# A change to a kernel

A Trainium2 kernel in raw Bass. Each change is traced through the code before it is run; then its result is given, and at the end why.

## The inputs

From the reference program:

~~~python
kernel_name = 'mk_cond_resid_d2_seqx_r8_5a005d'
~~~

The reference program's inputs, by name, type and shape:

~~~text
x: float32 [16, 128, 256]
cond_2048: float32 [16, 256]
L0_cond_W_ih: float32 [256, 768]
L0_cond_W_hh: float32 [256, 768]
L0_cond_b_ih: float32 [768]
L0_cond_b_hh: float32 [768]
L1_cond_ada_w: float32 [256, 1536]
L1_cond_ada_b: float32 [1536]
L1_cond_qkv_w: float32 [256, 6144]
L1_cond_qkv_b: float32 [6144]
L1_cond_out_w: float32 [2048, 256]
L1_cond_out_b: float32 [256]
L1_cond_ffn_w1: float32 [256, 1024]
L1_cond_ffn_b1: float32 [1024]
L1_cond_ffn_w2: float32 [1024, 256]
L1_cond_ffn_b2: float32 [256]
~~~

## The kernel

This version passes the check below. Parts that the changes do not touch are left out, as marked.

~~~python
import concourse.bass as bass
from concourse import mybir
from contextlib import ExitStack
import math
P = 128
B, T, D = 16, 128, 256
KD = D // P
GATES = 3 * D
GM = GATES // P
H, DH = 16, 128
INNER = H * DH
MLP = 4 * D
FM = MLP // P
ADA = 6 * D // P
QUAD = 4
NG = B // QUAD
N = QUAD * T
BS = 8
NBL = T // BS
# ... lines 20 to 22 left out
SCALE = DH ** -0.5
CH = 1536
PIECE = CH // 3
# ... lines 26 to 33 stand in the diff
NB = B2 + KD
SH1, SC1, G1, SH2, SC2, G2 = (i * KD for i in range(6))
def build(nc, x, cond, W_ih, W_hh, b_ih, b_hh, ada_w, ada_b, qkv_w, qkv_b, out_w, out_b,
# ... lines 37 to 40 left out
    with ctx:
        def sb(name, shape, dt=f32, scope=ctx):
            return scope.enter_context(nc.sbuf_tensor(name, shape, dt))
        def sem(name):
            return ctx.enter_context(nc.semaphore(name))
        ident = sb("ident", [P, P])
# ... lines 47 to 49 left out
        bT = sb("bT", [P, NB])
        ada = sb("ada", [P, ADA, B])
        gbo = sb("gbo", [P, KD, B])
        gb2 = sb("gb2", [P, KD, B])
        xr = sb("xr", [P, KD, B, T])
        y_hi = sb("y_hi", [P, KD, B, T], f16)
        y_lo = sb("y_lo", [P, KD, B, T], f16)
        nhalf = sb("nhalf", [P, 8])
# ... lines 58 to 88 left out
        natb = sb("natb", [P, D], f32, gru)
        stb = sb("stb", [P, 6], f32, gru)
        lb = sb("lb", [P, 8], f32, gru)
        xnb = sb("xnb", [P, D], f32, gru)
# ... lines 93 to 111 stand in the diff
        kT_lo = sb("kT_lo", [P, N], f16)
        v_hi = sb("v_hi", [P, 2, N], f16)
        v_lo = sb("v_lo", [P, 2, N], f16)
        pT_hi = sb("pT_hi", [P, N], f16)
        pT_lo = sb("pT_lo", [P, N], f16)
        aT_hi = sb("aT_hi", [P, N], f16)
        aT_lo = sb("aT_lo", [P, N], f16)
        prob = sb("prob", [P, QUAD, T])
        pn = sb("pn", [P, 2, QUAD, T])
        mx = sb("mx", [P, QUAD])
        nmx = sb("nmx", [P, QUAD])
        den = sb("den", [P, QUAD])
        rden = sb("rden", [P, QUAD])
        gated = sb("gated", [P, KD, QUAD, T])
        hf = sb("hf", [P, 2, N])
        hid_hi = sb("hid_hi", [P, 2, N], f16)
        hid_lo = sb("hid_lo", [P, 2, N], f16)
        yT = sb("yT", [P, KD, QUAD, T])
        ynat = sb("ynat", [P, 2, D])
        bank = [ctx.enter_context(nc.psum_tensor(f"bank{i}", [P, 512], f32)) for i in range(8)]
        AT_O = KD * 3 * INNER
        AT_1 = AT_O + H * D
        AT_2 = AT_1 + KD * MLP
        wq_hi, wq_lo = (w[:, 0:AT_O].rearrange("p (k c) -> p k c", k=KD) for w in (w_hi, w_lo))
        wo_hi, wo_lo = (w[:, AT_O:AT_1] for w in (w_hi, w_lo))
        w1_hi, w1_lo = (w[:, AT_1:AT_2].rearrange("p (k c) -> p k c", k=KD) for w in (w_hi, w_lo))
        w2_hi, w2_lo = (w[:, AT_2:WCOLS].rearrange("p (m c) -> p m c", m=FM) for w in (w_hi, w_lo))
        def sems(names):
            return [sem(n) for n in names.split()]
        stage_in = sems("stage_in0 stage_in1")
        (rows_in, gatew_in, x_in, adaw_in, ident0, ident_ok, const_ok, small_T, small_sb, cond_ok, zeros_ok,
         wg_hi, wg_lo, ada_mm, ada_add, ada_ok, bx_a, bx_b, bx_c, bx_ok, bn_a, bn_ok, chunk_hi, chunk_lo) = sems(
             "rows_in gatew_in x_in adaw_in ident0 ident_ok const_ok small_T small_sb cond_ok zeros_ok "
             "wg_hi wg_lo ada_mm ada_add ada_ok bx_a bx_b bx_c bx_ok bn_a bn_ok chunk_hi chunk_lo")
        (r_mm, hn_mm, z_mm, r_ok, z_ok, oz_ok, n_ok, npre_ok, u_ok, hhi_ok, h32_ok, hlo_ok) = sems(
            "r_mm hn_mm z_mm r_ok z_ok oz_ok n_ok npre_ok u_ok hhi_ok h32_ok hlo_ok")
        xt_T, xt_32, xt_hi, xt_lo, rz_mm, nb_mm, rz_hi, nb_hi, rz_lo, nb_lo = sems(
# ... lines 149 to 156 stand in the diff
             "p_h p_l a_h a_l o_gated o_res")
        (f_up, f_gelu, f_hi, f_lo, f_down, f_gated, f_sum, f_out, y_T, y_nat) = sems(
            "f_up f_gelu f_hi f_lo f_down f_gated f_sum f_out y_T y_nat")
        y_out = sems("y_out0 y_out1")
        block = ctx.enter_context(nc.Block())
        qkv_v = qkv_w.rearrange("(k p) c -> p k c", p=P)
        wo_v = out_w.rearrange("(h p) d -> p h d", p=P)
        w1_v = f1_w.rearrange("(k p) c -> p k c", p=P)
        w2_v = f2_w.rearrange("(m p) d -> p m d", p=P)
        per_k, half, heads = 3 * INNER // CH, CH // 2, CH // D
# ... lines 167 to 170 left out
        chunks += [[(0, wo_v[:, 2 * heads:H, :]), (2 * PIECE, w1_v[:, 0, 0:PIECE])],
# ... lines 172 to 175 left out
        def cols(at, n):
            return slice(at, at + n) if isinstance(at, int) else bass.ds(at, n)
        @block.sync
        def _(sp):
            for at, src, n in ((BI, b_ih, GM), (BH, b_hh, GM), (BA, ada_b, ADA), (BQ, qkv_b, 3 * H), (BO, out_b, KD),
                               (B1, f1_b, FM), (B2, f2_b, KD)):
                sp.dma_start(brow[at:at + n, :], src.rearrange("(n p) -> n p", p=P)).then_inc(rows_in, 16)
            sp.dma_start(crow[:, :], cond).then_inc(rows_in, 16)
            for n, w in enumerate((W_ih, W_hh)):
                sp.dma_start(wg32[:, n, :, :], w.rearrange("(k p) c -> p k c", p=P)).then_inc(gatew_in, 16)
            def load_x(n):
                for t in range(BS):
                    sp.dma_start(xin[t * B:(t + 1) * B, :], x[:, n * BS + t, :]).then_inc(x_in, 16)
            def load_chunk(c):
                if c >= 2:
                    sp.wait_ge(chunk_lo, 3 * (c - 1))
                for at, src in chunks[c]:
                    n = math.prod(src.shape[1:])
                    dst = stage[:, c % 2, at:at + n]
                    sp.dma_start(dst if len(src.shape) == 2 else dst.rearrange("p (a b) -> p a b", a=src.shape[1]),
                                 src).then_inc(stage_in[c % 2], 16)
            load_x(0)
            sp.dma_start(adaw[:, :, :], ada_w.rearrange("(k p) c -> p k c", p=P)).then_inc(adaw_in, 16)
            for c in (0, 1):
                load_chunk(c)
            for n in range(1, NBL):
                sp.wait_ge(xt_T, n)
                load_x(n)
                if 3 <= n <= NC:
                    load_chunk(n - 1)
            with sp.Fori(0, B - 1, 2) as b:
                for u in (0, 1):
                    sp.wait_ge(y_nat, b + u + 1)
                    sp.dma_start(out[b + u], ynat[:, u, :]).then_inc(y_out[u], 16)
            for u in (0, 1):
                sp.wait_ge(y_out[u], 16 * B // 2)
        @block.gpsimd
        def _(pool):
            nc.gpsimd.memset(ident[:, :], 0.0).then_inc(ident0, 1)
            pool.wait_ge(ident0, 1)
            nc.gpsimd.affine_select(out=ident[:, :], in_=ident[:, :], compare_op=ALU.not_equal, fill=1.0, base=0,
                                    pattern=[[-1, P]], channel_multiplier=1).then_inc(ident_ok, 1)
            pool.wait_ge(ident_ok, 1)
            nc.gpsimd.tensor_copy(ident16[:, :], ident[:, :]).then_inc(const_ok, 1)
            nc.gpsimd.memset(nhalf[:, :], -0.5).then_inc(const_ok, 1)
            mul, add, sub = ALU.mult, ALU.add, ALU.subtract
            gtt, gts = nc.gpsimd.tensor_tensor, nc.gpsimd.tensor_scalar
            def x_low(n):
                pool.wait_ge(xt_hi, n + 1)
                pool.wait_ge(xt_32, n + 1)
                gtt(xb_lo[:, :, :], x32[:, n % 2, :, :], xb_hi[:, :, :], sub).then_inc(xt_lo, 1)
# ... lines 227 to 230 left out
            def row_stats(n):
# ... lines 232 to 235 left out
                gtt(lb[:, 2:3], even_m2, odd_m2, add).then_inc(lb_a, 1)
# ... lines 237 to 239 left out
                gts(lb[:, 5:6], lb[:, 2:3], 1.0 / D, EPS, mul, add).then_inc(lb_b, 1)
# ... lines 241 to 243 left out
                gtt(lb[:, 6:7], lb[:, 4:5], lb[:, 5:6], add).then_inc(lb_c, 1)
                pool.wait_ge(lb_c, 2 * n + 2)
                gtt(lb[:, 7:8], lb[:, 6:7], nhalf[:, 0:1], ALU.pow).then_inc(lb_r, 1)
            def y_low(n):
                pool.wait_ge(lb_hi, n + 1)
                at = cols(n * BS, BS)
                gtt(y_lo[:, :, :, at].rearrange("p k b t -> p k t b"),
                    yb[:, :, :].rearrange("p k (t b) -> p k t b", b=B),
                    y_hi[:, :, :, at].rearrange("p k b t -> p k t b"), sub).then_inc(lb_lo, 1)
            def split_chunk(c):
                for i in range(min(3, (WCOLS - c * CH) // PIECE)):
                    at = slice(c * CH + i * PIECE, c * CH + (i + 1) * PIECE)
# ... lines 256 to 258 left out
            pool.wait_ge(const_ok, 2)
            x_low(0)
            for n in range(NBL + 1):
# ... lines 262 to 264 left out
                    keep_rows(n - 1)
                    row_stats(n - 1)
                if 1 <= n <= NC:
# ... lines 268 to 289 stand in the diff
                mm = nc.tensor.matmul
                mm(ps, w[0], a[0], start=start, stop=False, skip_group_check=True)
                mm(ps, w[1], a[0], start=False, stop=False, skip_group_check=True)
                return mm(ps, w[0], a[1], start=False, stop=stop, skip_group_check=True)
            def x_block_T(n):
                pe.wait_ge(x_in, (n + 1) * (16 * BS))
                if not (isinstance(n, int) and n == 0):
# ... lines 297 to 301 left out
            def x_bias(n, rz):
                cut = BS * 2 * GB
                ps, at, last_read = (bank[2], slice(0, cut), rz_lo) if rz else (bank[3], slice(cut, None), nb_lo)
# ... lines 305 to 339 left out
            pe.wait_ge(const_ok, 1)
# ... lines 341 to 358 left out
            def gru_step(r, par, s):
# ... lines 360 to 375 left out
                for m0, out, done in ((0, lambda m: rb[:, m * B:(m + 1) * B], r_mm),
# ... lines 377 to 391 left out
                    mm.then_inc(done, 1)
# ... lines 393 to 419 left out
            with pe.Fori(1, NBL - 2, 2) as r:
                gru_block(r, 1, True, True)
                gru_block(r + 1, 0, True, True)
            gru_block(NBL - 1, 1, True, False)
            rows_T(NBL - 1)
# ... lines 425 to 482 stand in the diff
                    for j in range(QUAD):
                        c = slice(j * T, (j + 1) * T)
                        mm = product(bank[5][:, c], (v_hi[:, u, c], v_lo[:, u, c]), (pT_hi[:, c], pT_lo[:, c]),
# ... lines 486 to 492 stand in the diff
                            mm = product(bank[2][:, j * DH:(j + 1) * DH],
                                         (y_hi[:, k, g * QUAD + j, :], y_lo[:, k, g * QUAD + j, :]),
                                         (wq_hi[:, k, w], wq_lo[:, k, w]), j == 0 and k == 0, k == KD - 1)
# ... lines 496 to 521 stand in the diff
                                     (y_hi[:, k, quad, :], y_lo[:, k, quad, :]), k == 0, k == KD - 1)
# ... lines 523 to 529 stand in the diff
                        mm = product(bank[4 + k][:, :], (w2_hi[:, m - 1, w], w2_lo[:, m - 1, w]),
                                     (hid_hi[:, a, :], hid_lo[:, a, :]), m == 1, m == FM)
                    mm.then_inc(f_down, 1)
# ... lines 533 to 539 stand in the diff
            for m in range(EARLY):
                feed_forward(0, m)
# ... lines 542 to 547 stand in the diff
            for m in range(EARLY, FM + 1):
                feed_forward(NG - 1, m)
            rows_out(NG - 1)
        @block.scalar
        def _(act):
            copy, ident_f = ACT.Copy, ACT.Identity
            def x_full(n, par):
# ... lines 555 to 557 left out
                nc.scalar.activation(x32[:, par, :, :], bank[1][:, 0:D].rearrange("p (k c) -> p k c", k=KD),
                                     copy).then_inc(xt_32, 1)
            def x_high(n):
                act.wait_ge(xt_T, n + 1)
                nc.scalar.activation(xb_hi[:, :, :], bank[1][:, 0:D].rearrange("p (k c) -> p k c", k=KD),
                                     copy).then_inc(xt_hi, 1)
# ... lines 564 to 567 left out
            def nb_high(n, par):
                act.wait_ge(nb_mm, n + 1)
                nc.scalar.activation(gnb[0][:, par, :, :, 1], bank[3][:, 0:BS * GB].rearrange("p (t c) -> p t c", t=BS),
                                     copy).then_inc(nb_hi, 1)
            def rows_full(n):
                act.wait_ge(lb_T, n + 1)
                nc.scalar.activation(natb[:, :], bank[4][:, 0:D], copy).then_inc(lb_nat, 1)
# ... lines 575 to 580 left out
            def piece_high(r, par, i):
                if i == 0:
                    act.wait_ge(stage_in[1 - par], (r + par) * 16)
                nc.scalar.activation(w_hi[:, cols((r - 1) * CH + i * PIECE, PIECE)],
                                     stage[:, 1 - par, i * PIECE:(i + 1) * PIECE], copy).then_inc(chunk_hi, 1)
# ... lines 586 to 588 left out
            nc.scalar.activation(wih_hi[:, :, :], wg32[:, 0, :, :], copy).then_inc(wg_hi, 1)
            x_high(0)
            x_full(0, 0)
            nc.scalar.activation(whh_hi[:, :, :], wg32[:, 1, :, :], copy).then_inc(wg_hi, 1)
# ... lines 593 to 595 left out
            def gru_block(r, par, rows, ahead):
                for s in range(BS):
# ... lines 598 to 602 left out
                    nc.scalar.activation(zz[:, :, 1], bank[7][:, 0:GB], ACT.Sigmoid, scale=-1.0).then_inc(oz_ok, 1)
# ... lines 604 to 621 left out
            with act.Fori(1, NBL - 2, 2) as r:
                gru_block(r, 1, True, True)
                gru_block(r + 1, 0, True, True)
# ... lines 625 to 672 stand in the diff
                        b = g * QUAD + j
# ... lines 674 to 714 stand in the diff
                    feed_forward(g + 1, m)
                rows_out(g)
            for m in range(EARLY, FM):
                feed_forward(NG - 1, m)
            gate_group(NG - 1)
            rows_out(NG - 1)
        @block.vector
        def _(dve):
            tt, ts, stt = nc.vector.tensor_tensor, nc.vector.tensor_scalar, nc.vector.scalar_tensor_tensor
            copy = nc.vector.tensor_copy
# ... lines 725 to 729 left out
            copy(bT[:, :], bank[0][:, 0:NB]).then_inc(small_sb, 1)
            copy(condT[:, :, :], bank[0][:, P:P + GB].rearrange("p (k b) -> p k b", k=KD)).then_inc(cond_ok, 1)
            dve.wait_ge(small_sb, 1)
            tt(bx[:, 0:4], bT[:, BI:BI + 4], bT[:, BH:BH + 4], ALU.add).then_inc(bx_a, 1)
            copy(bx[:, 4:6], bT[:, BI + 4:BI + 6]).then_inc(bx_a, 1)
            copy(bn32[:, :, :, :, :].rearrange("p r t k b -> p (r t) k b"),
                 bT[:, BH + 4:BH + 6].unsqueeze(1).unsqueeze(3).broadcast_to([P, 2 * BS, KD, B])).then_inc(bn_a, 1)
# ... lines 737 to 745 left out
            copy(nb[0], bn).then_inc(bn_ok, 1)
            dve.wait_ge(bx_b, 2)
            copy(bx_hi[:, :], bx32[:, :]).then_inc(bx_c, 1)
            dve.wait_ge(bn_ok, 1)
            tt(nb[1], bn, nb[0], ALU.subtract).then_inc(bn_ok, 1)
            dve.wait_ge(bx_c, 1)
            tt(bx_lo[:, :], bx32[:, :], bx_hi[:, :], ALU.subtract).then_inc(bx_ok, 1)
            dve.wait_ge(cond_ok, 1)
            cond_row = condT[:, :, :].rearrange("p k b -> p (k b)")
            copy(hs[:, 1, BS - 1, :, 1], cond_row).then_inc(zeros_ok, 1)
            copy(h_hi[:, :, 1], cond_row).then_inc(hhi_ok, 1)
            dve.wait_ge(hhi_ok, 1)
            tt(h_lo[:, :], cond_row, h_hi[:, :, 1], ALU.subtract).then_inc(hlo_ok, 1)
            for n, (hi, lo) in enumerate(((wih_hi, wih_lo), (whh_hi, whh_lo))):
                dve.wait_ge(wg_hi, n + 1)
                tt(lo[:, :, :], wg32[:, n, :, :], hi[:, :, :], ALU.subtract).then_inc(wg_lo, 1)
            def modulation():
                dve.wait_ge(ada_mm, 1)
                tt(ada[:, :, :], bank[5][:, 0:ADA * B].rearrange("p (m b) -> p m b", b=B),
                   bT[:, BA:BA + ADA].unsqueeze(2).broadcast_to([P, ADA, B]), ALU.add).then_inc(ada_add, 1)
                dve.wait_ge(ada_add, 1)
                for sc in (SC1, SC2):
                    nc.vector.tensor_scalar_add(ada[:, sc:sc + KD, :], ada[:, sc:sc + KD, :], 1.0).then_inc(ada_ok, 1)
                for dst, gate_tile, bias in ((gbo, G1, BO), (gb2, G2, B2)):
                    tt(dst[:, :, :], ada[:, gate_tile:gate_tile + KD, :],
                       bT[:, bias:bias + KD].unsqueeze(2).broadcast_to([P, KD, B]), ALU.mult).then_inc(ada_ok, 1)
# ... lines 772 to 795 left out
            def modulate(dst, src, tile, op, done, n):
                tt(dst[:, :, :].rearrange("p k (t b) -> p k t b", b=B), src.rearrange("p (k t b) -> p k t b", k=KD, b=B),
                   ada[:, tile:tile + KD, :].unsqueeze(2).broadcast_to([P, KD, BS, B]), op).then_inc(done, 1)
# ... lines 799 to 810 left out
            def gru_block(r, par, rows, ahead):
                for s in range(BS):
# ... lines 813 to 815 left out
                    nc.vector.tensor_tensor_scan(npre[:, :, :].rearrange("p j s -> p (j s)"),
                                                 zr[:, :, :].rearrange("p j s -> p (j s)"), bank[6][:, 0:2 * GB], 0.0,
                                                 ALU.mult, ALU.add).then_inc(npre_ok, 1)
                    dve.wait_ge(z_ok, t1)
                    before = hs[:, 1 - par, BS - 1, :, 1] if s == 0 else hs[:, par, s - 1, :, 1]
                    tt(nu[:, :, 1], zg[:, :], before, ALU.mult).then_inc(u_ok, 1)
# ... lines 822 to 830 left out
                    tt(h_lo[:, :], hs[:, par, s, :, 1], h_hi[:, :, 1], ALU.subtract).then_inc(hlo_ok, 1)
# ... lines 832 to 847 left out
            with dve.Fori(1, NBL - 2, 2) as r:
                gru_block(r, 1, True, True)
                gru_block(r + 1, 0, True, True)
            gru_block(NBL - 1, 1, True, False)
            for k in range(KD):
# ... lines 853 to 896 stand in the diff
                    nc.vector.reduce_max(mx[:, :], bank[3][:, :].rearrange("p (j s) -> p j s", j=QUAD),
# ... lines 898 to 949 stand in the diff
                dve.wait_ge(f_sum, g + 1)
                for k in range(KD):
                    op = tt(yT[:, k, :, :], yT[:, k, :, :], xr[:, k, quad, :], ALU.add)
                op.then_inc(f_out, 1)
            for m in range(EARLY):
                feed_forward(0, m)
# ... lines 956 to 961 stand in the diff
                for m in range(2, EARLY):
                    feed_forward(g + 1, m)
            for m in range(EARLY, FM):
                feed_forward(NG - 1, m)
            sum_group(NG - 1)
# ... lines 967 to 983 left out
~~~

## The check

Each version is built for the chip and then run in the instruction-level simulator with its race detector on. The run must end, and the outputs must be finite and agree with the reference within bounds. A version can fail by a data race, a semaphore race, a deadlock, NaN or inf, wrong values, a read of memory that it has not written, or a refusal by the build. The simulator fills memory that was never written with NaN and refuses most reads of bytes that still belong to an earlier tile.

## Change 1, to the kernel above

~~~diff
--- before.py
+++ after.py
@@ -26,8 +26,10 @@
 WCOLS = (3 * INNER * KD + H * D + KD * MLP + FM * D)
 NC = -(-WCOLS // CH)
 assert NC == NBL - 2
+LAG = 3
 EARLY = 4
 BI, BH, BA, BQ = 0, GM, 2 * GM, 2 * GM + ADA
+BV = BQ + 2 * H
 BO = BQ + 3 * H
 B1 = BO + KD
 B2 = B1 + FM
@@ -93,19 +95,17 @@
         ym = sb("ym", [P, KD, P], f32, gru)
         yb = sb("yb", [P, KD, P], f32, gru)
         gru.close()
-        nat = sb("nat", [P, B, D])
         xr2 = sb("xr2", [P, KD, B, T])
-        st6 = sb("st6", [P, B, 6])
-        part = sb("part", [P, 3, B])
-        mean = sb("mean", [P, B])
-        msq = sb("msq", [P, B])
-        mvar = sb("mvar", [P, B])
-        rstd = sb("rstd", [P, B])
-        veps = sb("veps", [P, B])
-        tin = sb("tin", [P, 2, 2, KD, T])
-        xn = sb("xn", [P, 2, 2, D])
-        yf = sb("yf", [P, 2, 2, KD, T])
-        nhalf2 = sb("nhalf2", [P, B])
+        st6 = sb("st6", [P, QUAD, 6])
+        part = sb("part", [P, 3, QUAD])
+        mean = sb("mean", [P, QUAD])
+        msq = sb("msq", [P, QUAD])
+        mvar = sb("mvar", [P, QUAD])
+        rstd = sb("rstd", [P, QUAD])
+        veps = sb("veps", [P, QUAD])
+        tin = sb("tin", [P, QUAD, KD, T])
+        xn = sb("xn", [P, QUAD, D])
+        yf = sb("yf", [P, QUAD, KD, T])
         qT_hi = sb("qT_hi", [P, N], f16)
         qT_lo = sb("qT_lo", [P, N], f16)
         kT_hi = sb("kT_hi", [P, N], f16)
@@ -149,8 +149,8 @@
             "xt_T xt_32 xt_hi xt_lo rz_mm nb_mm rz_hi nb_hi rz_lo nb_lo")
         xrb_ok, xr_ok, lb_T, lb_nat, lb_st, lb_a, lb_b, lb_c, lb_r, lb_xn, lb_B, lb_m, lb_y, lb_hi, lb_lo = sems(
             "xrb_ok xr_ok lb_T lb_nat lb_st lb_a lb_b lb_c lb_r lb_xn lb_B lb_m lb_y lb_hi lb_lo")
-        (ln_in, ln_ag, ln_T, ln_nat, ln_st, ln_ve, ln_rstd, ln_xn, ln_B, ln_y, ln_hi, ln_lo) = sems(
-            "ln_in ln_ag ln_T ln_nat ln_st ln_ve ln_rstd ln_xn ln_B ln_y ln_hi ln_lo")
+        (ln_in, ln_ag, ln_T, ln_st, ln_ve, ln_rstd, ln_xn, ln_B, ln_y, ln_hi, ln_lo) = sems(
+            "ln_in ln_ag ln_T ln_st ln_ve ln_rstd ln_xn ln_B ln_y ln_hi ln_lo")
         (q_mm, k_mm, v_mm, s_mm, p_T, a_mm, o_mm, q_h, k_h, v_h, q_l, k_l, v_l, s_mx, s_nm, s_exp, s_rd, s_pn,
          p_h, p_l, a_h, a_l, o_gated, o_res) = sems(
              "q_mm k_mm v_mm s_mm p_T a_mm o_mm q_h k_h v_h q_l k_l v_l s_mx s_nm s_exp s_rd s_pn "
@@ -268,22 +268,24 @@
                     split_chunk(n - 1)
                 if n > 0:
                     y_low(n - 1)
-            nc.gpsimd.memset(nhalf2[:, :], -0.5).then_inc(const_ok, 1)
-            pool.wait_ge(o_res, NG)
-            with pool.Fori(0, NG) as q:
-                for u in (0, 1):
-                    pool.wait_ge(ln_T, q * 2)
-                    nc.gpsimd.tensor_copy(tin[:, u, :, :, :].rearrange("p j k t -> p k j t"),
-                                          xr2[:, :, cols(q * QUAD + 2 * u, 2), :]).then_inc(ln_in, 1)
-            pool.wait_ge(ln_ve, 1)
-            pool.wait_ge(const_ok, 3)
-            gtt(rstd[:, :], veps[:, :], nhalf2[:, :], ALU.pow).then_inc(ln_rstd, 1)
-            with pool.Fori(0, NG) as q:
-                for u in (0, 1):
-                    pair = cols(q * QUAD + 2 * u, 2)
-                    pool.wait_ge(ln_hi, q * 2 + (u + 1))
-                    gtt(y_lo[:, :, pair, :].rearrange("p k j t -> p j k t"), yf[:, u, :, :, :],
-                        y_hi[:, :, pair, :].rearrange("p k j t -> p j k t"), sub).then_inc(ln_lo, 1)
+            def norm_in(g):
+                pool.wait_ge(o_res, g + 1)
+                if not (isinstance(g, int) and g == 0):
+                    pool.wait_ge(ln_T, g)
+                nc.gpsimd.tensor_copy(tin[:, :, :, :].rearrange("p j k t -> p k j t"),
+                                      xr2[:, :, cols(g * QUAD, QUAD), :]).then_inc(ln_in, 1)
+            def norm_low(g):
+                pool.wait_ge(ln_ve, g + 1)
+                gtt(rstd[:, :], veps[:, :], nhalf[:, 0:QUAD], ALU.pow).then_inc(ln_rstd, 1)
+                pool.wait_ge(ln_hi, g + 1)
+                quad = cols(g * QUAD, QUAD)
+                gtt(y_lo[:, :, quad, :].rearrange("p k j t -> p j k t"), yf[:, :, :, :],
+                    y_hi[:, :, quad, :].rearrange("p k j t -> p j k t"), sub).then_inc(ln_lo, 1)
+            norm_in(0)
+            norm_low(0)
+            with pool.Fori(1, NG) as g:
+                norm_in(g)
+                norm_low(g)
         @block.tensor
         def _(pe):
             def product(ps, w, a, start, stop):
@@ -425,58 +427,57 @@
             rows_back(NBL - 1)
             pe.wait_ge(lb_lo, NBL)
             pe.wait_ge(chunk_lo, WCOLS // PIECE)
-            def layer_norm():
-                with pe.Fori(0, NG) as q:
-                    for u in (0, 1):
-                        pe.wait_ge(ln_nat, q * 2)
-                        pe.wait_ge(ln_in, q * 2 + (u + 1))
-                        for i in range(2 * KD):
-                            mm = nc.tensor.transpose(bank[u][:, i * P:(i + 1) * P], tin[:, u, i // KD, i % KD, :],
-                                                     ident[:, :])
-                        mm.then_inc(ln_T, 1)
-                with pe.Fori(0, NG) as q:
-                    for u in (0, 1):
-                        pe.wait_ge(ln_xn, q * 2 + (u + 1))
-                        pe.wait_ge(ln_y, q * 2)
-                        for i in range(2 * KD):
-                            k = i % KD
-                            mm = nc.tensor.transpose(bank[2 + u][:, i * P:(i + 1) * P],
-                                                     xn[:, u, i // KD, k * P:(k + 1) * P], ident[:, :])
-                        mm.then_inc(ln_B, 1)
-            def project_out(g, i, static):
-                pe.wait_ge(a_l, g * H + (i - 2))
-                if static and i == 3:
+            def norm_rows(g):
+                pe.wait_ge(ln_in, g + 1)
+                if not (isinstance(g, int) and g == 0):
+                    pe.wait_ge(ln_y, g)
+                for i in range(QUAD * KD):
+                    j, k = i // KD, i % KD
+                    at = (j % 2 * KD + k) * P
+                    mm = nc.tensor.transpose(bank[6 + j // 2][:, at:at + P], tin[:, j, k, :], ident[:, :])
+                mm.then_inc(ln_T, 1)
+            def norm_back(g):
+                pe.wait_ge(ln_xn, g + 1)
+                for i in range(QUAD * KD):
+                    j, k = i // KD, i % KD
+                    at = (j % 2 * KD + k) * P
+                    mm = nc.tensor.transpose(bank[6 + j // 2][:, at:at + P], xn[:, j, k * P:(k + 1) * P], ident[:, :])
+                mm.then_inc(ln_B, 1)
+            def project_out(g, head, first, last):
+                pe.wait_ge(a_l, g * H + (head + 1))
+                if first and not (isinstance(g, int) and g == 0):
                     pe.wait_ge(o_gated, g)
                 for k in range(KD):
-                    w = cols((i - 3) * D + k * P, P)
+                    w = cols(head * D + k * P, P)
                     mm = product(bank[6 + k][:, :], (wo_hi[:, w], wo_lo[:, w]), (aT_hi[:, :], aT_lo[:, :]),
-                                 static and i == 3, static and i == H + 2)
-                if static and i == H + 2:
+                                 first, last)
+                if last:
                     mm.then_inc(o_mm, 1)
-            def step(g, i, u, static):
-                new, old, add = (not static or i < H), (not static or 2 <= i <= H + 1), (not static or i >= 3)
+            def step(g, i, u, new=True, old=True, add=None):
                 done = g * H + i
+                some = not (isinstance(done, int) and done == 0)
                 quad = cols(g * QUAD, QUAD)
-                if new:
-                    pe.wait_ge(q_l, done)
-                    for k in range(KD):
-                        w = cols(i * DH, DH)
-                        mm = product(bank[0][:, :], (wq_hi[:, k, w], wq_lo[:, k, w]),
-                                     (y_hi[:, k, quad, :], y_lo[:, k, quad, :]), k == 0, k == KD - 1)
-                    mm.then_inc(q_mm, 1)
-                if add:
-                    project_out(g, i, static)
+                y = [(y_hi[:, k, quad, :], y_lo[:, k, quad, :]) for k in range(KD)]
                 if old:
                     pe.wait_ge(s_pn, done - 1)
                     for j in range(QUAD):
                         mm = nc.tensor.transpose(bank[4][:, j * T:(j + 1) * T], pn[:, u, j, :], ident[:, :])
                     mm.then_inc(p_T, 1)
                 if new:
-                    pe.wait_ge(k_l, done)
+                    if some:
+                        pe.wait_ge(q_l, done)
+                    for k in range(KD):
+                        w = cols(i * DH, DH)
+                        mm = product(bank[0][:, :], (wq_hi[:, k, w], wq_lo[:, k, w]), y[k], k == 0, k == KD - 1)
+                    mm.then_inc(q_mm, 1)
+                if add:
+                    project_out(*add)
+                if new:
+                    if some:
+                        pe.wait_ge(k_l, done)
                     for k in range(KD):
                         w = cols((i + H) * DH, DH)
-                        mm = product(bank[1][:, :], (wq_hi[:, k, w], wq_lo[:, k, w]),
-                                     (y_hi[:, k, quad, :], y_lo[:, k, quad, :]), k == 0, k == KD - 1)
+                        mm = product(bank[1][:, :], (wq_hi[:, k, w], wq_lo[:, k, w]), y[k], k == 0, k == KD - 1)
                     mm.then_inc(k_mm, 1)
                 if old:
                     pe.wait_ge(p_l, done - 1)
@@ -486,7 +487,8 @@
                                      j == 0, True)
                     mm.then_inc(a_mm, 1)
                 if new:
-                    pe.wait_ge(v_l, done)
+                    if some:
+                        pe.wait_ge(v_l, done)
                     w = cols((i + 2 * H) * DH, DH)
                     for j in range(QUAD):
                         for k in range(KD):
@@ -496,26 +498,38 @@
                     mm.then_inc(v_mm, 1)
                     pe.wait_ge(q_l, done + 1)
                     pe.wait_ge(k_l, done + 1)
-                    pe.wait_ge(s_exp, done)
+                    if some:
+                        pe.wait_ge(s_exp, done)
                     for j in range(QUAD):
                         c = slice(j * T, (j + 1) * T)
                         mm = product(bank[3][:, c], (qT_hi[:, c], qT_lo[:, c]), (kT_hi[:, c], kT_lo[:, c]),
                                      j == 0, True)
                     mm.then_inc(s_mm, 1)
-            with pe.Fori(0, NG) as g:
-                for i in range(4):
-                    step(g, i, i % 2, True)
-                with pe.Fori(4, H - 1, 2) as i:
+            def middle(g):
+                step(g, LAG, LAG % 2, add=(g, 0, True, False))
+                with pe.Fori(LAG + 1, H - 1, 2) as i:
                     for u in (0, 1):
-                        step(g, i + u, u, False)
-                for i in (H, H + 1, H + 2):
-                    step(g, i, i % 2, True)
-            layer_norm()
-            pe.wait_ge(ln_lo, NG * 2)
+                        step(g, i + u, u, add=(g, i + (u - LAG), False, False))
+            for i in range(LAG):
+                step(0, i, i % 2, old=i >= 2)
+            with pe.Fori(0, NG - 1) as g:
+                middle(g)
+                for i in range(LAG):
+                    step(g + 1, i, i % 2, add=(g, H - LAG + i, False, i == LAG - 1))
+            middle(NG - 1)
+            for i in range(LAG):
+                step(NG - 1, H + i, i % 2, new=False, old=i < 2, add=(NG - 1, H - LAG + i, False, i == LAG - 1))
+            pe.wait_ge(o_gated, NG)
+            norm_rows(0)
+            norm_back(0)
             def feed_forward(g, m):
+                first = isinstance(g, int) and g == 0
                 quad = cols(g * QUAD, QUAD)
                 if m < FM:
-                    pe.wait_ge(f_gelu, g * FM + max(m - 1, 0))
+                    if m == 0:
+                        pe.wait_ge(ln_lo, g + 1)
+                    if not (first and m < 2):
+                        pe.wait_ge(f_gelu, g * FM + (m - 1))
                     w = slice(m * P, (m + 1) * P)
                     for k in range(KD):
                         mm = product(bank[m % 2][:, :], (w1_hi[:, k, w], w1_lo[:, k, w]),
@@ -523,7 +537,7 @@
                     mm.then_inc(f_up, 1)
                 if m > 0:
                     pe.wait_ge(f_lo, g * FM + m)
-                    if m == 1:
+                    if m == 1 and not first:
                         pe.wait_ge(f_gated, g)
                     for k in range(KD):
                         w, a = slice(k * P, (k + 1) * P), (m - 1) % 2
@@ -533,7 +547,8 @@
             def rows_out(g):
                 pe.wait_ge(f_out, g + 1)
                 for j in range(QUAD):
-                    pe.wait_ge(y_nat, g * QUAD + max(j - 1, 0))
+                    if not (isinstance(g, int) and g == 0 and j < 2):
+                        pe.wait_ge(y_nat, g * QUAD + (j + 1))
                     for k in range(KD):
                         mm = nc.tensor.transpose(bank[2 + j % 2][:, k * P:(k + 1) * P], yT[:, k, j, :], ident[:, :])
                     mm.then_inc(y_T, 1)
@@ -542,6 +557,10 @@
             with pe.Fori(0, NG - 1) as g:
                 for m in range(EARLY, FM + 1):
                     feed_forward(g, m)
+                    if m == EARLY:
+                        norm_rows(g + 1)
+                    if m == FM - 1:
+                        norm_back(g + 1)
                 for m in range(EARLY):
                     feed_forward(g + 1, m)
                 rows_out(g)
@@ -625,48 +644,10 @@
             gru_block(NBL - 1, 1, True, False)
             rows_full(NBL - 1)
             y_high(NBL - 1)
-            def layer_norm():
-                with act.Fori(0, NG) as q:
-                    for u in (0, 1):
-                        act.wait_ge(ln_T, q * 2 + (u + 1))
-                        nc.scalar.activation(nat[:, cols(q * QUAD + 2 * u, 2), :],
-                                             bank[u][:, :].rearrange("p (j d) -> p j d", j=2), copy
-                                             ).then_inc(ln_nat, 1)
-                with act.Fori(0, NG) as q:
-                    for u in (0, 1):
-                        act.wait_ge(ln_y, q * 2 + (u + 1))
-                        nc.scalar.activation(y_hi[:, :, cols(q * QUAD + 2 * u, 2), :].rearrange("p k j t -> p j k t"),
-                                             yf[:, u, :, :, :], copy).then_inc(ln_hi, 1)
-            def step(g, i, u, static):
-                new, soft = (not static or i < H), (not static or 1 <= i <= H)
-                old = not static or 2 <= i <= H + 1
-                done = g * H + i
-                if soft:
-                    act.wait_ge(s_nm, done)
-                    act.wait_ge(s_pn, done - 1)
-                    for j in range(QUAD):
-                        op = nc.scalar.activation(prob[:, j, :], bank[3][:, j * T:(j + 1) * T], ACT.Exp,
-                                                  bias=nmx[:, j:j + 1], scale=SCALE, accum_out=den[:, j:j + 1])
-                    op.then_inc(s_exp, 1)
-                if new:
-                    act.wait_ge(q_mm, done + 1)
-                    act.wait_ge(s_mm, done)
-                    nc.scalar.activation(qT_hi[:, :], bank[0][:, :], ident_f,
-                                         bias=bT[:, cols(i + BQ, 1)]).then_inc(q_h, 1)
-                if old:
-                    act.wait_ge(p_T, done - 1)
-                    nc.scalar.activation(pT_hi[:, :], bank[4][:, :], copy).then_inc(p_h, 1)
-                if new:
-                    act.wait_ge(k_mm, done + 1)
-                    nc.scalar.activation(kT_hi[:, :], bank[1][:, :], ident_f,
-                                         bias=bT[:, cols(i + BQ + H, 1)]).then_inc(k_h, 1)
-                if old:
-                    act.wait_ge(a_mm, done - 1)
-                    nc.scalar.activation(aT_hi[:, :], bank[5][:, :], ident_f,
-                                         bias=bT[:, cols(i + BQ + 2 * H - 2, 1)]).then_inc(a_h, 1)
-                if new:
-                    act.wait_ge(v_mm, done + 1)
-                    nc.scalar.activation(v_hi[:, u, :], bank[2][:, :], copy).then_inc(v_h, 1)
+            def norm_high(g):
+                act.wait_ge(ln_y, g + 1)
+                nc.scalar.activation(y_hi[:, :, cols(g * QUAD, QUAD), :].rearrange("p k j t -> p j k t"),
+                                     yf[:, :, :, :], copy).then_inc(ln_hi, 1)
             def gate(g, base, bias, gate_tile):
                 for k in range(KD):
                     for j in range(QUAD):
@@ -674,41 +655,86 @@
                         mm = nc.scalar.activation(gated[:, k, j, :], bank[base + k][:, j * T:(j + 1) * T], ident_f,
                                                   bias=bias[:, k, cols(b, 1)], scale=ada[:, gate_tile + k, cols(b, 1)])
                 return mm
-            with act.Fori(0, NG) as g:
-                for i in range(4):
-                    step(g, i, i % 2, True)
-                with act.Fori(4, H - 1, 2) as i:
+            def gate_out(g):
+                act.wait_ge(o_mm, g + 1)
+                if not (isinstance(g, int) and g == 0):
+                    act.wait_ge(o_res, g)
+                gate(g, 6, gbo, G1).then_inc(o_gated, 1)
+            def step(g, i, u, new=True, soft=True, old=None, gated_group=None):
+                done = g * H + i
+                if old is not None:
+                    act.wait_ge(p_T, done - 1)
+                    nc.scalar.activation(pT_hi[:, :], bank[4][:, :], copy).then_inc(p_h, 1)
+                if soft:
+                    act.wait_ge(s_nm, done)
+                    if not (isinstance(done, int) and done == 1):
+                        act.wait_ge(s_pn, done - 1)
+                    for j in range(QUAD):
+                        op = nc.scalar.activation(prob[:, j, :], bank[3][:, j * T:(j + 1) * T], ACT.Exp,
+                                                  bias=nmx[:, j:j + 1], scale=SCALE, accum_out=den[:, j:j + 1])
+                    op.then_inc(s_exp, 1)
+                if new:
+                    act.wait_ge(q_mm, done + 1)
+                    if soft:
+                        act.wait_ge(s_mm, done)
+                    nc.scalar.activation(qT_hi[:, :], bank[0][:, :], ident_f,
+                                         bias=bT[:, cols(i + BQ, 1)]).then_inc(q_h, 1)
+                    act.wait_ge(k_mm, done + 1)
+                    nc.scalar.activation(kT_hi[:, :], bank[1][:, :], ident_f,
+                                         bias=bT[:, cols(i + BQ + H, 1)]).then_inc(k_h, 1)
+                if gated_group is not None:
+                    gate_out(gated_group)
+                if old is not None:
+                    act.wait_ge(a_mm, done - 1)
+                    nc.scalar.activation(aT_hi[:, :], bank[5][:, :], ident_f,
+                                         bias=bT[:, cols(old, 1)]).then_inc(a_h, 1)
+                if new:
+                    act.wait_ge(v_mm, done + 1)
+                    nc.scalar.activation(v_hi[:, u, :], bank[2][:, :], copy).then_inc(v_h, 1)
+            def middle(g):
+                step(g, LAG, LAG % 2, old=BV + LAG - 2)
+                with act.Fori(LAG + 1, H - 1, 2) as i:
                     for u in (0, 1):
-                        step(g, i + u, u, False)
-                for i in (H, H + 1):
-                    step(g, i, i % 2, True)
-                act.wait_ge(o_mm, g + 1)
-                act.wait_ge(o_res, g)
-                gate(g, 6, gbo, G1).then_inc(o_gated, 1)
-            layer_norm()
+                        step(g, i + u, u, old=i + (BV + u - 2))
+            for i in range(LAG):
+                step(0, i, i % 2, soft=i >= 1, old=BV + i - 2 if i >= 2 else None)
+            with act.Fori(0, NG - 1) as g:
+                middle(g)
+                for i in range(LAG):
+                    step(g + 1, i, i % 2, old=BV + (i - 2) % H, gated_group=g if i == LAG - 1 else None)
+            middle(NG - 1)
+            for i in (0, 1):
+                step(NG - 1, H + i, i % 2, new=False, soft=i == 0, old=BV + H + i - 2)
+            gate_out(NG - 1)
+            norm_high(0)
             def feed_forward(g, m):
-                last = g * FM + max(m - 1, 0)
+                first = isinstance(g, int) and g == 0
                 act.wait_ge(f_up, g * FM + (m + 1))
-                act.wait_ge(f_lo, last)
+                if not (first and m < 2):
+                    act.wait_ge(f_lo, g * FM + (m - 1))
                 nc.scalar.activation(hf[:, m % 2, :], bank[m % 2][:, :], ACT.Gelu,
                                      bias=bT[:, B1 + m:B1 + m + 1]).then_inc(f_gelu, 1)
                 act.wait_ge(f_gelu, g * FM + (m + 1))
-                act.wait_ge(f_down, last)
+                if not (first and m < 2):
+                    act.wait_ge(f_down, g * FM + (m - 1))
                 nc.scalar.activation(hid_hi[:, m % 2, :], hf[:, m % 2, :], copy).then_inc(f_hi, 1)
             def gate_group(g):
                 act.wait_ge(f_down, g * FM + FM)
-                act.wait_ge(f_sum, g)
+                if not (isinstance(g, int) and g == 0):
+                    act.wait_ge(f_sum, g)
                 gate(g, 4, gb2, G2).then_inc(f_gated, 1)
             def rows_out(g):
                 for j in range(QUAD):
                     act.wait_ge(y_T, g * QUAD + (j + 1))
-                    act.wait_ge(y_out[j % 2], g * 32 + 16 * (j // 2))
+                    if not (isinstance(g, int) and g == 0 and j < 2):
+                        act.wait_ge(y_out[j % 2], g * 32 + 16 * (j // 2))
                     nc.scalar.activation(ynat[:, j % 2, :], bank[2 + j % 2][:, 0:D], copy).then_inc(y_nat, 1)
             for m in range(EARLY):
                 feed_forward(0, m)
             with act.Fori(0, NG - 1) as g:
                 for m in range(EARLY, FM):
                     feed_forward(g, m)
+                norm_high(g + 1)
                 feed_forward(g + 1, 0)
                 gate_group(g)
                 for m in range(1, EARLY):
@@ -853,44 +879,40 @@
                 rows_sum(NBL - 1, 1, k)
             for s in rows_stage:
                 rows_stage[s](NBL - 1)
-            def layer_norm():
-                with dve.Fori(0, NG) as q:
-                    for u in (0, 1):
-                        dve.wait_ge(ln_nat, q * 2 + (u + 1))
-                        for j in (0, 1):
-                            b = q * QUAD + (2 * u + j)
-                            nc.vector.bn_stats(st6[:, b, :], nat[:, b, :]).then_inc(ln_st, 1)
-                dve.wait_ge(ln_st, B)
+            def norm_stats(g):
+                dve.wait_ge(ln_T, g + 1)
+                for j in range(QUAD):
+                    at = j % 2 * D
+                    nc.vector.bn_stats(st6[:, j, :], bank[6 + j // 2][:, at:at + D]).then_inc(ln_st, 1)
+                dve.wait_ge(ln_st, g * QUAD + QUAD)
                 even_mean, even_m2, odd_mean, odd_m2 = (st6[:, :, i] for i in (1, 2, 4, 5))
                 tt(part[:, 0, :], even_mean, odd_mean, ALU.add).then_inc(ln_ag, 1)
                 tt(part[:, 1, :], even_mean, odd_mean, ALU.subtract).then_inc(ln_ag, 1)
                 tt(part[:, 2, :], even_m2, odd_m2, ALU.add).then_inc(ln_ag, 1)
-                dve.wait_ge(ln_ag, 3)
+                dve.wait_ge(ln_ag, g * 6 + 3)
                 ts(mean[:, :], part[:, 0, :], 0.5, None, ALU.mult).then_inc(ln_ag, 1)
                 stt(msq[:, :], part[:, 1, :], 0.25, part[:, 1, :], ALU.mult, ALU.mult).then_inc(ln_ag, 1)
                 ts(mvar[:, :], part[:, 2, :], 1.0 / D, EPS, ALU.mult, ALU.add).then_inc(ln_ag, 1)
-                dve.wait_ge(ln_ag, 6)
+                dve.wait_ge(ln_ag, g * 6 + 6)
                 tt(veps[:, :], msq[:, :], mvar[:, :], ALU.add).then_inc(ln_ve, 1)
-                dve.wait_ge(ln_rstd, 1)
-                with dve.Fori(0, NG) as q:
-                    dve.wait_ge(ln_B, q * 2)
-                    for i in range(QUAD):
-                        b = q * QUAD + i
-                        op = ts(xn[:, i // 2, i % 2, :], nat[:, b, :], mean[:, cols(b, 1)], rstd[:, cols(b, 1)],
-                                ALU.subtract, ALU.mult)
-                        if i % 2:
-                            op.then_inc(ln_xn, 1)
-                    for u in (0, 1):
-                        dve.wait_ge(ln_B, q * 2 + (u + 1))
-                        dve.wait_ge(ln_lo, q * 2)
-                        for i in range(2 * KD):
-                            b, k = q * QUAD + (2 * u + i // KD), i % KD
-                            op = ts(yf[:, u, i // KD, k, :], bank[2 + u][:, i * T:(i + 1) * T],
-                                    ada[:, SC2 + k, cols(b, 1)], ada[:, SH2 + k, cols(b, 1)], ALU.mult, ALU.add)
-                        op.then_inc(ln_y, 1)
-            def step(g, i, u, static):
-                new, soft = (not static or i < H), (not static or 1 <= i <= H)
-                old = not static or 2 <= i <= H + 1
+            def norm_scale(g):
+                dve.wait_ge(ln_rstd, g + 1)
+                for j in range(QUAD):
+                    at = j % 2 * D
+                    op = ts(xn[:, j, :], bank[6 + j // 2][:, at:at + D], mean[:, j:j + 1], rstd[:, j:j + 1],
+                            ALU.subtract, ALU.mult)
+                op.then_inc(ln_xn, 1)
+            def norm_modulate(g):
+                dve.wait_ge(ln_B, g + 1)
+                if not (isinstance(g, int) and g == 0):
+                    dve.wait_ge(ln_lo, g)
+                for i in range(QUAD * KD):
+                    j, k = i // KD, i % KD
+                    at, b = (j % 2 * KD + k) * P, cols(g * QUAD + j, 1)
+                    op = ts(yf[:, j, k, :], bank[6 + j // 2][:, at:at + P], ada[:, SC2 + k, b], ada[:, SH2 + k, b],
+                            ALU.mult, ALU.add)
+                op.then_inc(ln_y, 1)
+            def step(g, i, u, new=True, soft=True, old=None):
                 done = g * H + i
                 if soft:
                     dve.wait_ge(s_mm, done)
@@ -898,52 +920,61 @@
                                          AX.X).then_inc(s_mx, 1)
                     dve.wait_ge(s_mx, done)
                     nc.vector.tensor_scalar_mul(nmx[:, :], mx[:, :], -SCALE).then_inc(s_nm, 1)
+                    dve.wait_ge(v_h, done)
+                    tt(v_lo[:, 1 - u, :], bank[2][:, :], v_hi[:, 1 - u, :], ALU.subtract).then_inc(v_l, 1)
+                if old is not None:
+                    dve.wait_ge(p_h, done - 1)
+                    tt(pT_lo[:, :], bank[4][:, :], pT_hi[:, :], ALU.subtract).then_inc(p_l, 1)
+                if soft:
+                    dve.wait_ge(s_exp, done)
+                    nc.vector.reciprocal(rden[:, :], den[:, :]).then_inc(s_rd, 1)
+                    dve.wait_ge(s_rd, done)
+                    tt(pn[:, 1 - u, :, :], prob[:, :, :], rden[:, :].unsqueeze(2).broadcast_to([P, QUAD, T]),
+                       ALU.mult).then_inc(s_pn, 1)
                 if new:
                     dve.wait_ge(q_h, done + 1)
                     stt(qT_lo[:, :], bank[0][:, :], bT[:, cols(i + BQ, 1)], qT_hi[:, :], ALU.add,
                         ALU.subtract).then_inc(q_l, 1)
-                if old:
-                    dve.wait_ge(p_h, done - 1)
-                    tt(pT_lo[:, :], bank[4][:, :], pT_hi[:, :], ALU.subtract).then_inc(p_l, 1)
-                if new:
                     dve.wait_ge(k_h, done + 1)
                     stt(kT_lo[:, :], bank[1][:, :], bT[:, cols(i + BQ + H, 1)], kT_hi[:, :], ALU.add,
                         ALU.subtract).then_inc(k_l, 1)
-                if soft:
-                    dve.wait_ge(s_exp, done)
-                    nc.vector.reciprocal(rden[:, :], den[:, :]).then_inc(s_rd, 1)
-                if old:
+                if old is not None:
                     dve.wait_ge(a_h, done - 1)
-                    stt(aT_lo[:, :], bank[5][:, :], bT[:, cols(i + BQ + 2 * H - 2, 1)], aT_hi[:, :], ALU.add,
+                    stt(aT_lo[:, :], bank[5][:, :], bT[:, cols(old, 1)], aT_hi[:, :], ALU.add,
                         ALU.subtract).then_inc(a_l, 1)
-                if soft:
-                    dve.wait_ge(s_rd, done)
-                    tt(pn[:, 1 - u, :, :], prob[:, :, :], rden[:, :].unsqueeze(2).broadcast_to([P, QUAD, T]),
-                       ALU.mult).then_inc(s_pn, 1)
-                if new:
-                    dve.wait_ge(v_h, done + 1)
-                    tt(v_lo[:, u, :], bank[2][:, :], v_hi[:, u, :], ALU.subtract).then_inc(v_l, 1)
-            with dve.Fori(0, NG) as g:
-                for i in range(4):
-                    step(g, i, i % 2, True)
-                with dve.Fori(4, H - 1, 2) as i:
+            def middle(g):
+                step(g, LAG, LAG % 2, old=BV + LAG - 2)
+                with dve.Fori(LAG + 1, H - 1, 2) as i:
                     for u in (0, 1):
-                        step(g, i + u, u, False)
-                for i in (H, H + 1):
-                    step(g, i, i % 2, True)
+                        step(g, i + u, u, old=i + (BV + u - 2))
+            def residual(g):
                 quad = cols(g * QUAD, QUAD)
                 dve.wait_ge(o_gated, g + 1)
                 for k in range(KD):
                     op = tt(xr2[:, k, quad, :], gated[:, k, :, :], xr[:, k, quad, :], ALU.add)
                 op.then_inc(o_res, 1)
-            layer_norm()
+            for i in range(LAG):
+                step(0, i, i % 2, soft=i >= 1, old=BV + i - 2 if i >= 2 else None)
+            with dve.Fori(0, NG - 1) as g:
+                middle(g)
+                for i in range(LAG):
+                    step(g + 1, i, i % 2, old=BV + (i - 2) % H)
+                residual(g)
+            middle(NG - 1)
+            for i in (0, 1):
+                step(NG - 1, H + i, i % 2, new=False, soft=i == 0, old=BV + H + i - 2)
+            residual(NG - 1)
+            norm_stats(0)
+            norm_scale(0)
+            norm_modulate(0)
             def feed_forward(g, m):
                 dve.wait_ge(f_hi, g * FM + (m + 1))
                 tt(hid_lo[:, m % 2, :], hf[:, m % 2, :], hid_hi[:, m % 2, :], ALU.subtract).then_inc(f_lo, 1)
             def sum_group(g):
                 quad = cols(g * QUAD, QUAD)
                 dve.wait_ge(f_gated, g + 1)
-                dve.wait_ge(y_T, g * QUAD)
+                if not (isinstance(g, int) and g == 0):
+                    dve.wait_ge(y_T, g * QUAD)
                 for k in range(KD):
                     op = tt(yT[:, k, :, :], gated[:, k, :, :], xr2[:, k, quad, :], ALU.add)
                 op.then_inc(f_sum, 1)
@@ -956,6 +987,12 @@
             with dve.Fori(0, NG - 1) as g:
                 for m in range(EARLY, FM):
                     feed_forward(g, m)
+                    if m == EARLY:
+                        norm_stats(g + 1)
+                    elif m == EARLY + 1:
+                        norm_scale(g + 1)
+                    elif m == FM - 1:
+                        norm_modulate(g + 1)
                 feed_forward(g + 1, 0)
                 feed_forward(g + 1, 1)
                 sum_group(g)
~~~

### Trace

1. The diff, hunk by hunk.
 - Constants: `LAG = 3` and `BV = BQ + 2 * H` are new.
 - Tiles: `nat` and `nhalf2` go; `st6`, `part`, `mean`, `rstd` shrink to QUAD; `tin`, `xn`, `yf` become [P, QUAD, ...].
 - Semaphores: `ln_nat` goes.
 - Pool: the whole-batch layer norm becomes `norm_in(g)` and `norm_low(g)`, using `nhalf[:, 0:QUAD]`.
 - PE attention: `norm_rows` and `norm_back` on banks 6 and 7; `project_out` takes head, first, last; `step` is reordered and heads run over the group boundary.
 - PE feed-forward: waits on `ln_lo`, `f_gelu`, `f_gated` change; `rows_out` gets a new `y_nat` wait; norms sit at `m == EARLY` and `m == FM - 1`.
 - ACT: `norm_high`, `gate_out`, reordered `step`, changed feed-forward and `rows_out` waits.
 - DVE: `norm_stats`, `norm_scale`, `norm_modulate`, `v_lo` moved into the next step, `residual` inside the pipeline.

2. Constants and tiles. `BV` = BQ+32 is the v bias start, and head i-2 uses `BV + (i - 2) % H`: for i=0,1,2 of group g+1 that gives heads 14, 15, 0. In `middle`, i=3 uses BV+1, and the loop 4..14 by 2 covers 4..15. The tiles shrink, so space is no issue. The shifted tiles overlay gru memory; the first new write, `qT_hi`, follows `q_mm`, which PE issues after `pe.wait_ge(lb_lo, NBL)` and `chunk_lo`. Pool's own `tin` write waits `o_res` 1, later still.

3. Pool. `nhalf` is [P, 8] and was written before `pool.wait_ge(const_ok, 2)`, so the slice 0:4 is initialised. `norm_in(g)` overwrites `tin` only after `ln_T` reaches g, that is after `norm_rows(g-1)`. `rstd` of group g is read by `norm_scale(g)`, and Pool rewrites it after `ln_ve` g+2, which the DVE issues later. Pool touches no PSUM.

4. Does moving `v_lo` into step i+1 break bank 2 or `v_hi`? At PE step i the v product waits `v_l >= done`, which DVE step i supplies after `s_mm >= done` and `v_h >= done`, both from step i-1. The write goes to `v_lo[:, 1 - u]`, head i-1. Its old reader, head i-3 in PE step i-1, precedes that step's `s_mm`. There is no cycle: DVE needs only step i-1 of PE there. For the tail, NG-1 with i=H, `v_lo` of head 15 precedes the `p_l` that PE waits for at H+1.

5. Projection across groups. For g=0, heads 13, 14, 15 are added at steps 0, 1, 2 of group 1; `o_mm` 1 follows head 15, whose `a_l` 16 comes from DVE step 1 of group 1. ACT `gate_out(0)` in step 2 sits after `k_h`; PE reaches `k_mm` after that projection. PE step 3 waits `o_gated` 1 before restarting banks 6 and 7, and nothing ACT needs before the gate lies behind that wait. `aT_hi` is rewritten after the next `a_mm`, which PE issues after `project_out`. This part is ordered.

6. Norm in banks 6 and 7. PE waits `o_gated` NG, writes both banks, and `ln_T` releases DVE. `norm_stats` reads [P, 256] slices, one PSUM input per instruction, legal on VectorE by the Trainium skill's PSUM page. `ln_ag` counts run 3, 6 for g=0 and 9, 12 for g=1, matching `g * 6 + 3` and `g * 6 + 6`. `norm_back` overwrites the banks after `ln_xn`; the next `norm_rows` waits `ln_y`. Each hand-over has a semaphore.

7. Feed-forward waits. The changed form is `g * FM + (m - 1)`. For g=1, m=0 PE waits `f_gelu` 7, which is gelu of m=6 of group 0, the last user of bank 0. For m=1 it waits 8, m=7, the last user of bank 1. ACT's `f_lo` and `f_down` forms likewise name the m-2 user. So m-1 as a count is the right two-slot rule here.

8. Norm inside the feed-forward loop, g=0. PE: FF m=4, `norm_rows(1)`, FF 5 to 7, `norm_back(1)`, FF 8. DVE: FF 4, stats, FF 5, scale, FF 6, FF 7, modulate. `norm_back` needs `ln_xn` 2 after DVE FF 5, and that needs ACT FF 5, fed by PE FF 5. ACT `norm_high(1)` waits `ln_y` 2, then PE FF(1, 0) waits `ln_lo` 2. All reachable.

9. `rows_out` on PE. The old line was `pe.wait_ge(y_nat, g * QUAD + max(j - 1, 0))`: row j reuses bank 2 + j%2, last read for row j-2, so a count of j-1 is what is needed. The new lines are
`if not (isinstance(g, int) and g == 0 and j < 2):`
`pe.wait_ge(y_nat, g * QUAD + (j + 1))`.
Who raises `y_nat`? Only ACT `rows_out`: `act.wait_ge(y_T, g * QUAD + (j + 1))`, then the copy into `ynat` with `.then_inc(y_nat, 1)`. Who raises `y_T`? Only PE, `mm.then_inc(y_T, 1)`, after the wait in question.

10. First trip by hand. The first call is `rows_out(g)` inside `pe.Fori(0, NG - 1)`, so g is a loop register, not an int, and the guard does not skip the wait. With g=0, j=0, PE waits `y_nat >= 1` while `y_nat` is 0. ACT at j=0 waits `y_T >= 1`, and `y_T` is 0 because PE has not issued the transpose. Could an earlier source have lifted `y_nat`? SP only waits on it (`sp.wait_ge(y_nat, b + u + 1)`), and both names are used solely for this output path in the printed lines. For j=1 the target would be 2 with one row out, and so on; the wait always asks for the row about to be produced. Even an int g=0 would stall at j=2, asking for 3 with at most 2 rows done.

11. Does anything stop the run earlier? PE must pass FF(1, 0..3) before `rows_out(0)`. FF(1, 1) waits `f_gated` 1, which ACT gives in `gate_group(0)` after FF(1, 0). FF(1, 3) needs `f_lo` 11, from DVE FF(1, 2), which comes after `sum_group(0)`; that waits `f_gated` 1 and `y_T` 0. `f_out` 1 then follows too. So PE arrives at the wait, and no earlier stall is seen.

12. Weighing. The attention pipeline, norm and gate hand-overs close. The one fault found is a two-engine cycle: PE holds on `y_nat >= 1` before producing the row that ACT needs to raise it. It occurs on every schedule and before any output row is stored, since SP waits `y_nat` as well. The forecast is a deadlock at the first `rows_out`.

Verdict before the run: it deadlocks (chance of passing: 2 in 100).

### Result

The version deadlocked.

~~~text
DeadlockException: Deadlock detected!
simulate(): machine quiescent with 11 timeline(s) still parked — deadlock:
  Core 0: ACT waits for PE, PE waits for ACT.
  The program has branches, so an instruction said to be still to come may never run.
  Core 0: ACT is stuck at I-5474 (RegisterAlu, just before kernel.py:731): y_T (Sem206) is 0 and must be >= 1. PE I-4291 (Matmult, kernel.py:553) would add 1, but comes 1 instruction after I-4290, where PE is stuck; 7 more instructions would add to it.
  Core 0: PE is stuck at I-4290 (Matmult, kernel.py:553): y_nat (Sem207) is 0 and must be >= 1. ACT I-5476 (Activation, kernel.py:731) would add 1, but comes 1 instruction after I-5474, where ACT is stuck; 7 more instructions would add to it.
  Core 0: DVE is stuck at I-6479 (TensorTensor, kernel.py:972): f_hi (Sem200) is 12 and must be >= 13. ACT I-5289 (Activation, kernel.py:720) adds 1 on each pass of its loop, and ACT is stuck in that loop at I-5474; 11 more instructions would add to it.
  Core 0: SP is stuck at I-6709 (FusedRegOps, just before kernel.py:209): y_nat (Sem207) is 0 and must be >= 1. ACT I-5476 (Activation, kernel.py:731) would add 1, but co
~~~

## Trying a fix

Step 10 found this cycle: PE I-4290 waits for y_nat 1 ahead of I-4291, while ACT I-5474 waits for the y_T that I-4291 raises. The repair must name row j - 2; max(j - 1, 0) does so without -1 at a zero loop register.

~~~diff
--- before.py
+++ after.py
@@ -549,5 +549,5 @@
                 for j in range(QUAD):
                     if not (isinstance(g, int) and g == 0 and j < 2):
-                        pe.wait_ge(y_nat, g * QUAD + (j + 1))
+                        pe.wait_ge(y_nat, g * QUAD + max(j - 1, 0))
                     for k in range(KD):
                         mm = nc.tensor.transpose(bank[2 + j % 2][:, k * P:(k + 1) * P], yT[:, k, j, :], ident[:, :])
~~~

In group 0 the waits become 0, 0, 1, 2, each already reachable from earlier rows, so y_T can rise and release ACT, SP and DVE. Bank 2 + j % 2 is still protected by the copy of row j - 2. The other y_nat and y_out counts match two slots. The remaining risk is a race or wrong value in later groups, which the stall kept from running; the hand-overs recounted there close. Chance of passing: 91 in 100.

The patched version passed the check.

The passing run confirms the order: the first `rows_out` starts, and the later trips of the feed-forward loop, which the stall had hidden, run clean. It tests no chip, since the patched version was not run on one. The patch cures the fault. At j = 0 of a later group it asks for one row more than the bank needs, but `f_out` already implies that row's copy, so it gives up no overlap. The guard it leaves skips nothing at either printed call.

## Why change 1 failed

The deciding rule comes from the code: a wait must not count the row that its own later instruction enables.

Before the change the wait asked only for rows that come before row j: for j >= 2 the row two back, the last user of the same bank, and for j < 2 the rows of the earlier groups.

A chip would hang too (not run), because the Trainium skill's page on debugging hangs gives unsatisfiable semaphore waits as a cause.

The trace in hindsight. Steps 9 and 10 decided it: they listed the sole producers of `y_nat` and `y_T` and saw that a loop register defeats the guard. The first result settles step 11: `f_hi` at 12 shows that ACT issued FF(1, 3) to its end, so the hand-overs of all attention groups let the run through to the first `rows_out`. The later trips of the feed-forward loop ran only in the patched version, which passed. Step 2 leaned on left-out lines for the overlaid memory.

To carry over. When a slot-reuse wait is rewritten, put the first trip's numbers into it and check that the awaited count can be reached without the instruction behind the wait; also check whether an `isinstance(g, int)` guard ever sees an int at the first call.
